# A change to a kernel

A Trainium2 kernel in raw Bass. Each change is traced through the code before it is run; then its result is given, and at the end why.

## The inputs

The reference program's inputs, by name, type and shape:

~~~text
x: float32 [50000, 128]
src: int32 [50000]
dst: int32 [50000]
edge_type_3: int32 [50000]
edge_type_8: int32 [50000]
L0_gnn_Wq: float32 [256, 128]
L0_gnn_bq: float32 [256]
L0_gnn_Wk: float32 [256, 128]
L0_gnn_bk: float32 [256]
L0_gnn_Wv: float32 [256, 128]
L0_gnn_bv: float32 [256]
L0_gnn_edge_emb: float32 [3, 256]
L0_gnn_Wo: float32 [128, 256]
L0_gnn_bo: float32 [128]
L1_gnn_weight: float32 [8, 128, 128]
L1_gnn_self_loop_weight: float32 [128, 128]
L1_gnn_bias: float32 [128]
~~~

## The kernel

This version passes the check below. Parts that the changes do not touch are left out, as marked.

~~~python
import concourse.bass as bass
from concourse import mybir
from contextlib import ExitStack
F32 = mybir.dt.float32
I32 = mybir.dt.int32
ALU = mybir.AluOpType
ACT = mybir.ActivationFunctionType
AX = mybir.AxisListType
P = 128
D = 128
H = 8
DH = 32
HID = H * DH
N = 50000
E = 50000
T3 = 3
R = 8
J = 4
BF16 = mybir.dt.bfloat16
NT = 7
NB = -(-E // (P * J))
COLS = NB * J
ROWS = NB * P * J
EG = 4
G = P // EG
TOK = EG * H
NN = ROWS // (P * NT)
SPLIT = 3
EPS = 1e-5
SCALE = float(DH) ** -0.5
def is_past(b, k):
    return not isinstance(b, int) or b >= k
def exists(b, n=NB):
    return not isinstance(b, int) or 0 <= b < n
def counts(eng, *values):
# ... lines 36 to 41 stand in the diff
    with ctx:
        def sb(name, shape, dt=F32):
            return ctx.enter_context(nc.sbuf_tensor(name, shape, dt))
        def sem(name):
            return ctx.enter_context(nc.semaphore(name))
# ... lines 47 to 52 stand in the diff
        rel_no = sb("rel_no", [P, R], I32)
        part_no = sb("part_no", [P, 1], I32)
        part_f = sb("part_f", [P, 1])
        minus_half = sb("minus_half", [P, 2 * NT])
# ... lines 57 to 67 left out
        TR = SPLIT * T3
# ... lines 69 to 77 left out
        b_self = sb("b_self", [P, D])
        raw = sb("raw", [P, 4, COLS], I32)
        gather_idx = sb("gather_idx", [P, NB, 2 * J], I32)
# ... lines 81 to 88 stand in the diff
        rstd = sb("rstd", [P, 2 * NT])
        nbias = sb("nbias", [P, 2 * NT])
        hg = sb("hg", [P, 2 * J, D])
# ... lines 92 to 94 left out
        k_blk = sb("k_blk", [P, G, J, TOK])
# ... lines 96 to 106 left out
        vT = sb("vT", [P, G * TOK])
        m_strip = sb("m_strip", [P, H, P])
# ... lines 109 to 114 stand in the diff
        count = sb("count", [P, J])
        moved = sb("moved", [P, J])
        s_keys = sb("s_keys", [P, NB, J])
# ... lines 118 to 126 left out
        ps_a = psum[:, 0:1024]
        ps_b = psum[:, 1024:2048]
        ps_c = psum[:, 2048:3072]
        ps_d = psum[:, 3072:3584]
        ps_e = psum[:, 3584:4096]
# ... lines 132 to 135 left out
        loaded = sem("loaded")
        pads_ready = sem("pads_ready")
        const_pool = sem("const_pool")
# ... lines 139 to 141 left out
        x1_set = sem("x1_set")
        prep = sem("prep")
# ... lines 144 to 155 stand in the diff
        hTd_ready = sem("hTd_ready")
        q_psum = sem("q_psum")
# ... lines 158 to 161 left out
        blocks_zero = sem("blocks_zero")
# ... lines 163 to 167 left out
        aT_ready = sem("aT_ready")
        m_psum = sem("m_psum")
# ... lines 170 to 175 stand in the diff
        earlier_ready = sem("earlier_ready")
        count_ready = sem("count_ready")
# ... lines 178 to 180 left out
        o_psum = sem("o_psum")
        o_ready = sem("o_ready")
# ... lines 183 to 196 stand in the diff
        nself = sem("nself")
        nself_out = [sem(f"nself_out{u}") for u in range(2)]
# ... lines 199 to 204 stand in the diff
        rows2_psum = sem("rows2_psum")
        y_psum = sem("y_psum")
# ... lines 207 to 224 left out
        n_x = [piece(big[0], NT * u, NT) for u in range(4)]
        n_h = [piece(big[1], NT * u, NT) for u in range(2)]
        n_out = [piece(big[1], NT * (2 + u), NT) for u in range(2)]
# ... lines 228 to 233 stand in the diff
        r_key = [mx[:, 0:J], den[:, 0:J]]
        r_sum = [summed[:], m_dense[:, 0]]
        r_picked = [own_sc, a_tok, q_tok, v_tok]
# ... lines 237 to 259 stand in the diff
                    sp.wait_ge(o_psum, b)
                sp.wait_ge(m_ready, now)
                for j in range(J):
                    for q in range(4):
                        sp.dma_start(m_dense[DH * q:DH * (q + 1), :, j, :],
                                     m_strip[DH * j:DH * (j + 1), q::4, :]).then_inc(m_moved, 16)
# ... lines 266 to 282 stand in the diff
            sp.wait_ge(added, 16 * J * NB)
# ... lines 284 to 290 left out
            def fin_load(n, u, parts, first):
                if not first:
                    sp.wait_ge(fin_done, n - 1)
                sp.dma_start(f_x[u][0:parts], node_part(x1, n, parts)).then_inc(fin_in[u], 16)
                sp.dma_start(f_agg[u][0:parts], node_part(agg, n, parts)).then_inc(fin_in[u], 16)
            def node_part(t, n, parts):
                return t[bass.ds(n * (P * J), parts * J), :].rearrange("(p k) d -> p k d", k=J)
            def fin_store(n, u, parts):
                sp.wait_ge(fin_done, n + 1)
                sp.dma_start(node_part(out, n, parts), f_out[u][0:parts]).then_inc(fin_out[u], 16)
# ... lines 301 to 314 left out
            for u in range(2):
                sp.wait_ge(fin_out[u], 16 * (NB // 2))
        @block.gpsimd
        def _(pool):
            nc.gpsimd.iota(dump[:], [[0, COLS]], base=N, channel_multiplier=1).then_inc(const_pool, 1)
            nc.gpsimd.iota(col_less_row[:], [[1, P]], base=0, channel_multiplier=-1).then_inc(const_pool, 1)
            nc.gpsimd.iota(edge_of_row[:], [[0, EG]], base=0, channel_multiplier=1).then_inc(const_pool, 1)
            nc.gpsimd.iota(edge_no[:], [[1, EG]], base=0, channel_multiplier=0).then_inc(const_pool, 1)
            nc.gpsimd.iota(rel_no[:], [[1, R]], base=0, channel_multiplier=0).then_inc(const_pool, 1)
# ... lines 324 to 349 stand in the diff
                if is_past(b, 1) or j > 0:
                    pool.wait_ge(added, before)
                nc.gpsimd.indirect_dma_start(
# ... lines 353 to 366 stand in the diff
                    gather(i + 2, (0, 1))
                if add:
                    scatter(i - 3, 2)
                if fetch:
                    gather(i + 2, (2, 3))
                if add:
# ... lines 373 to 405 stand in the diff
                now, before = counts(pool, b + 1, b - 1)
                pool.wait_ge(const_pool, CONSTS)
                pool.wait_ge(g2idx, now)
                if is_past(b, 2):
                    pool.wait_ge(rT_psum, before)
            def scatter2(b, u, j):
                before, = counts(pool, 16 * (J * b + j))
                pool.wait_ge(const_pool, CONSTS)
                if is_past(b, 1) or j > 0:
                    pool.wait_ge(added2, before)
                nc.gpsimd.indirect_dma_start(
                    agg, bass.IndirectOffsetOnAxis(ap=r_idx[u][:, j:j + 1], axis=0),
                    r_sum[u][:, j, :], None, compute_op=ALU.add).then_inc(added2, 16)
            def body2(b, u):
# ... lines 420 to 430 left out
                if exists(b + 2):
# ... lines 432 to 438 stand in the diff
                for j in range(J):
                    gather2(u, u, j)
            with pool.Fori(0, NB - 3, 2) as b:
# ... lines 442 to 446 left out
        def _(dve):
            prep_n = [0]
            def then(ins):
                prep_n[0] += 1
                ins.then_inc(prep, 1)
                dve.wait_ge(prep, prep_n[0])
            nc.vector.memset(zeros[:], 0.0)
            dve.wait_ge(const_pool, CONSTS)
# ... lines 455 to 460 stand in the diff
            then(nc.vector.tensor_scalar(edge_of_row[:], edge_of_row[:], EG - 1, None, ALU.bitwise_and))
# ... lines 462 to 467 stand in the diff
            for s in range(2):
                key = by_batch(raw[:, s, :])
                tab = (src_tab, dst_tab)[s]
                nc.vector.scalar_tensor_tensor(gather_idx[:, :, J * s:J * (s + 1)], key, float(N), key,
                                               ALU.is_lt, ALU.mult)
# ... lines 473 to 478 stand in the diff
                then(nc.vector.tensor_scalar(split_mask[0:rows, 2:3], part_f[0:rows], float(2 * n), None, ALU.is_ge))
                then(nc.vector.tensor_tensor(split_mask[0:rows, 1:2], split_mask[0:rows, 3:4], split_mask[0:rows, 2:3],
                                             ALU.subtract))
                then(nc.vector.tensor_scalar(split_mask[0:rows, 0:1], part_f[0:rows], float(n), None, ALU.is_lt))
            def split(full, parts, rows, part, rest):
                then(nc.vector.tensor_copy(part, full))
                then(nc.vector.tensor_scalar(parts, part, split_mask[0:rows, 0:1], None, ALU.mult))
                last = full
                for n in (1, 2):
# ... lines 488 to 491 left out
                    last = rest
# ... lines 493 to 496 left out
            then(nc.vector.scalar_tensor_tensor(type_of_row[0:TR], type_of_row[0:TR], -float(T3), part_f[0:TR],
                                                ALU.mult, ALU.add))
            dve.wait_ge(type_psum, 1)
            then(nc.vector.tensor_tensor(type_f[:, 0, :], ps_d[0:TR, 0:D], bo3[:], ALU.add))
# ... lines 501 to 526 stand in the diff
                own = own_edge[:].unsqueeze(1).to_broadcast([P, G * H, EG])
                dve.wait_ge(s_psum, b + 1)
                nc.vector.tensor_tensor(ov, sv, own, ALU.mult).then_inc(soft, 1)
            def softmax(b):
# ... lines 531 to 534 left out
                nc.vector.tensor_reduce(sc[:].rearrange("p g h -> p (g h)"), ov, AX.X, ALU.add).then_inc(soft, 1)
# ... lines 536 to 542 left out
                nc.vector.tensor_reduce(den[:], ex[:], AX.X, ALU.add).then_inc(soft, 1)
# ... lines 544 to 549 left out
                nc.vector.tensor_tensor(av, pr[:].rearrange("p g h -> p (g h)").unsqueeze(2).to_broadcast([P, G * H, EG]),
                                        own, ALU.mult).then_inc(soft, 1)
# ... lines 552 to 562 left out
            def stage_edges(b):
# ... lines 564 to 569 stand in the diff
                dve.wait_ge(rows_psum, b + 1)
                if is_past(b, 1):
                    dve.wait_ge(sum_psum, b)
                nc.vector.tensor_tensor(same[:], ps_a[:, 0:512].rearrange("p (j e) -> p j e", j=J),
                                        edge_f[:, 0:J].unsqueeze(2).to_broadcast([P, J, P]), ALU.is_equal
# ... lines 575 to 583 left out
                nc.vector.tensor_reduce(count[:], earlier[:], AX.X, ALU.add).then_inc(count_ready, 1)
# ... lines 585 to 588 left out
                nc.vector.tensor_tensor(s_keys[:, bass.ds(b, 1), :].rearrange("p b j -> p (b j)"), moved[:],
                                        edge_f[:, 0:J], ALU.add).then_inc(key_kept, 1)
            def scatter_rows(b):
# ... lines 592 to 594 left out
                nc.vector.tensor_copy(s_idx[:], s_keys[:, bass.ds(b, 1), :].rearrange("p b j -> p (b j)")
                                      ).then_inc(sidx_ready, 1)
# ... lines 597 to 612 stand in the diff
                    repeats(i - 2)
# ... lines 614 to 650 stand in the diff
                    dve.wait_ge(nself_out[v], n * 8 - 8 * v)
                nc.vector.tensor_tensor(n_out[v], n_self_ps(v), b_self[:].unsqueeze(1).to_broadcast([P, NT, D]),
# ... lines 653 to 663 stand in the diff
                for u in range(4):
                    node_body(n + u, u)
            for n in range(NN, NN + 3):
                node_body(n, n % 4)
            def gather2_rows(b, u):
                if is_past(b, 2):
                    dve.wait_ge(gathered2[u], 16 * J * (b // 2) if isinstance(b, int) else b * 32 - 32 * u)
# ... lines 671 to 673 left out
            def rel_stage(b, u):
# ... lines 675 to 680 stand in the diff
                dve.wait_ge(edge2, b + 1)
                nc.vector.tensor_tensor(hot[u], r_edge[u][:, 2 * J:3 * J].unsqueeze(2).to_broadcast([P, J, R]),
# ... lines 683 to 691 left out
                nc.vector.tensor_tensor(earlier[:], r_same[u][:], lower[:].unsqueeze(1).to_broadcast([P, J, P]),
                                        ALU.mult).then_inc(earlier2, 1)
                dve.wait_ge(earlier2, b + 1)
                nc.vector.tensor_reduce(count[:], earlier[:], AX.X, ALU.add).then_inc(count2, 1)
# ... lines 696 to 749 left out
            def fin(n, u, parts):
# ... lines 751 to 753 left out
                nc.vector.scalar_tensor_tensor(f_out[u][0:parts], f_agg[u][0:parts], 0.0, f_x[u][0:parts],
                                               ALU.max, ALU.add).then_inc(fin_done, 1)
# ... lines 756 to 760 left out
            fin(NB - 2, 0, P)
# ... lines 762 to 767 stand in the diff
            act.dma_start(wo[:], woT.rearrange("(a p) o -> p a o", p=P)).then_inc(loaded, 16)
            act.dma_start(emb[:], embT.rearrange("(a p) t -> p a t", p=P)).then_inc(loaded, 16)
            act.dma_start(bo3[:], bo.rearrange("(a d) -> a d", a=1).to_broadcast([TR, D])).then_inc(loaded, 16)
            act.dma_start(w_rel[:], wrel.rearrange("r d o -> d r o")).then_inc(loaded, 16)
            act.dma_start(w_self[:], wself).then_inc(loaded, 16)
# ... lines 773 to 785 stand in the diff
                    act.wait_ge(added, 16 * J * b)
                nc.scalar.copy(summed[:].rearrange("p j d -> p (j d)"), ps_e[:]).then_inc(sum_ready, 1)
            def exponent(b):
                act.wait_ge(soft, 8 * b + 4)
                nc.scalar.activation(ex[:], cen[:], ACT.Exp, scale=SCALE).then_inc(ex_ready, 1)
# ... lines 791 to 796 left out
            def turned(b):
                act.wait_ge(hT_psum_s, b + 1)
                nc.scalar.copy(hTs[:], ps_d[:]).then_inc(hTs_ready, 1)
                act.wait_ge(hT_psum_d, b + 1)
                nc.scalar.copy(hTd[:], ps_e[:]).then_inc(hTd_ready, 1)
# ... lines 802 to 818 left out
            def edge_out(b):
                act.wait_ge(o_psum, b + 1)
                if is_past(b, 1):
                    act.wait_ge(sum_psum, b)
# ... lines 823 to 844 stand in the diff
            for i in range(3):
# ... lines 846 to 848 left out
            for i in range(NB - 1, NB + 2):
                body(i)
# ... lines 851 to 864 stand in the diff
                        act.wait_ge(nself_psum, n - 2)
                    nc.scalar.copy(n_T[1 - v][:, 0:NT * P], n_T_ps(1 - v)).then_inc(nT_ready, 1)
# ... lines 867 to 872 left out
            def rel_turned(b, u):
# ... lines 874 to 876 left out
                nc.scalar.copy(r_T[u][:], ps_d[:]).then_inc(rT_ready, 1)
# ... lines 878 to 896 left out
        def _(pe):
            pe.wait_ge(loaded, 16 * LOADS)
            pe.wait_ge(const_ready, 1)
            for a in range(2):
                last = nc.tensor.matmul(ps_d[0:TR, 0:D], emb[:, a, :], wo[:, a, :], start=(a == 0), stop=(a == 1))
# ... lines 902 to 908 stand in the diff
                    last = nc.tensor.transpose(ps_d[:, P * j:P * (j + 1)], hg[:, j, :], ident[:])
                last.then_inc(hT_psum_s, 1)
                if is_past(b, 4):
                    pe.wait_ge(sum_ready, b - 3)
                for j in range(J):
                    last = nc.tensor.transpose(ps_e[:, P * j:P * (j + 1)], hg[:, J + j, :], ident[:])
                last.then_inc(hT_psum_d, 1)
            def projection(dest, n, w, cols, done):
                for half in range(2):
# ... lines 918 to 920 left out
                    for h in range(4 * half, 4 * half + 4):
                        for s in range(4):
                            last = nc.tensor.matmul(dest[DH * s:DH * (s + 1), P * h:P * (h + 1)],
# ... lines 924 to 936 left out
            def values(b):
                turned = hTd[:].rearrange("d (j n c e) -> d c n j e", j=J, c=4, e=EG)
                pe.wait_ge(q_ready, b + 1)
                projection(ps_c, 2, wv, lambda c: turned[:, c], v_psum)
            def scores(b):
                now, before = counts(pe, b + 1, b - 2)
# ... lines 943 to 945 left out
                pe.wait_ge(q_ready, now)
                if is_past(b, 3):
                    pe.wait_ge(hot_ready, before)
                for g in range(G):
                    c = g % 4
                    last = nc.tensor.matmul(ps_a[TOK * c:TOK * (c + 1), P * (g // 4):P * (g // 4 + 1)],
                                            q_tok[:, TOK * g:TOK * (g + 1)],
                                            k_blk[:, g].rearrange("p j t -> p (j t)"), start=True, stop=True)
                last.then_inc(s_psum, 1)
            def messages(b):
                turned_all, now = counts(pe, 4 * (b + 1), b + 1)
                pe.wait_ge(const_ready, 1)
                pe.wait_ge(aT_ready, turned_all)
                pe.wait_ge(vT_ready, now)
                for n in range(G):
                    g8, j = n // J, n % J
                    last = nc.tensor.matmul(ps_b[DH * j:DH * (j + 1), P * g8:P * (g8 + 1)],
# ... lines 963 to 979 stand in the diff
                pe.wait_ge(hot_ready, b + 1)
                for j in range(J):
# ... lines 982 to 984 left out
                    last = nc.tensor.matmul(o, type_hot[:, P * j:P * (j + 1)], type_out[:], start=False, stop=True)
                last.then_inc(o_psum, 1)
            def tile_sums(b):
                pe.wait_ge(o_ready, b + 1)
                pe.wait_ge(same_ready, b + 1)
                for j in range(J):
                    last = nc.tensor.matmul(ps_e[:, P * j:P * (j + 1)], same[:, j, :], out_e[:, j, :],
                                            start=True, stop=True)
                last.then_inc(sum_psum, 1)
# ... lines 994 to 1003 stand in the diff
                    keys(i + 1)
# ... lines 1005 to 1013 stand in the diff
            values(0)
# ... lines 1015 to 1018 left out
            for i in range(NB - 1, NB + 2):
                body(i)
# ... lines 1021 to 1027 stand in the diff
                        last = nc.tensor.transpose(n_T_ps(v)[:, P * k:P * (k + 1)], n_h[v][:, k, :], ident[:])
                    last.then_inc(nT_psum, 1)
                if exists(n - 1, NN):
# ... lines 1031 to 1033 left out
                    for k in range(NT):
                        last = nc.tensor.matmul(n_self_ps(1 - v)[:, k, :], n_T[1 - v][:, P * k:P * (k + 1)], w_self[:],
                                                start=True, stop=True)
                    last.then_inc(nself_psum, 1)
# ... lines 1038 to 1043 left out
            def rel_turn(b, u):
                pe.wait_ge(gathered2[u], 16 * J * (b // 2 + 1) if isinstance(b, int) else b * 32 + 64 - 32 * u)
# ... lines 1046 to 1060 stand in the diff
                    pe.wait_ge(rT_ready, b + 1)
                for j in js:
# ... lines 1063 to 1065 left out
                    for a in range(2):
                        last = nc.tensor.matmul(y[:, 512 * a:512 * (a + 1)], r_T[u][:, P * j:P * (j + 1)],
                                                w_rel[:, 4 * a:4 * (a + 1), :].rearrange("p r o -> p (r o)"),
                                                start=True, stop=True)
                    last.then_inc(y_psum, 1)
            def rel_sums(b, u):
# ... lines 1072 to 1075 left out
                for j in range(J):
                    last = nc.tensor.matmul(ps_c[:, P * j:P * (j + 1)], r_same[u][:, j, :], r_sel[u][:, j, :],
# ... lines 1078 to 1098 left out
def kernel(**inputs):
# ... lines 1100 to 1103 left out
    def turned(name):
        return np.ascontiguousarray(np.asarray(inputs[name]).T)
# ... lines 1106 to 1126 left out
~~~

## The check

Each version is built for the chip and then run in the instruction-level simulator with its race detector on. The run must end, and the outputs must be finite and agree with the reference within bounds. A version can fail by a data race, a semaphore race, a deadlock, NaN or inf, wrong values, a read of memory that it has not written, or a refusal by the build. The simulator fills memory that was never written with NaN and refuses most reads of bytes that still belong to an earlier tile.

## Change 1, to the kernel above

~~~diff
--- before.py
+++ after.py
@@ -36,6 +36,7 @@
     return [v if isinstance(v, int) else eng.to_reg(v) for v in values]
 def build(nc, x, src, dst, et3, et8, wqT, bqR, wkT, bkR, wvT, bvR, embT, woT, bo, wrel, wself, bias1, out):
     x1 = nc.dram_tensor("x1", (ROWS, D), F32, kind="Internal").ap()
+    h1 = nc.dram_tensor("h1", (ROWS, D), F32, kind="Internal").ap()
     h2 = nc.dram_tensor("h2", (ROWS, D), F32, kind="Internal").ap()
     agg = nc.dram_tensor("agg", (ROWS, D), F32, kind="Internal").ap()
     ctx = ExitStack()
@@ -47,6 +48,7 @@
         ident = sb("ident", [P, P])
         lower = sb("lower", [P, P])
         col_less_row = sb("col_less_row", [P, P], I32)
+        ident_b = sb("ident_b", [P, P], BF16)
         own_edge = sb("own_edge", [P, EG])
         edge_of_row = sb("edge_of_row", [P, EG], I32)
         edge_no = sb("edge_no", [P, EG], I32)
@@ -81,8 +83,10 @@
         dump = sb("dump", [P, COLS], I32)
         src_tab = sb("src_tab", [P, NB, 3 * J])
         dst_tab = sb("dst_tab", [P, NB, 3 * J])
+        src_parts = sb("src_parts", [P, NB, 3 * J], BF16)
+        dst_parts = sb("dst_parts", [P, NB, 3 * J], BF16)
+        key_bits = sb("key_bits", [P, COLS], I32)
         g_idx = sb("g_idx", [P, 2 * J], I32)
-        xg = sb("xg", [P, 2 * J, D])
         stats = sb("stats", [P, 2 * NT, 6])
         mv = sb("mv", [P, 2 * NT, 2])
         var_e = sb("var_e", [P, 2 * NT])
@@ -109,6 +113,8 @@
         m_dense = sb("m_dense", [P, 2, J, P])
         edge_f = sb("edge_f", [P, 3 * J])
         edge_f2 = sb("edge_f2", [P, 3 * J])
+        edge_p = sb("edge_p", [P, 3 * J], BF16)
+        edge_p2 = sb("edge_p2", [P, 3 * J], BF16)
         same = sb("same", [P, J, P])
         same_b = sb("same_b", [P, J, P])
         earlier = sb("earlier", [P, J, P])
@@ -144,12 +150,6 @@
         block = ctx.enter_context(nc.Block())
         gidx_ready = sem("gidx_ready")
         gathered = sem("gathered")
-        stats_done = sem("stats_done")
-        mv_done = sem("mv_done")
-        var_ready = sem("var_ready")
-        rstd_ready = sem("rstd_ready")
-        nbias_ready = sem("nbias_ready")
-        h_ready = sem("h_ready")
         hT_psum_s = sem("hT_psum_s")
         hT_psum_d = sem("hT_psum_d")
         hTs_ready = sem("hTs_ready")
@@ -170,6 +170,7 @@
         m_ready = sem("m_ready")
         m_moved = sem("m_moved")
         edge_ready = sem("edge_ready")
+        parts_ready = sem("parts_ready")
         rows_psum = sem("rows_psum")
         same_ready = sem("same_ready")
         hot_ready = sem("hot_ready")
@@ -183,14 +184,20 @@
         sum_psum = sem("sum_psum")
         sum_ready = sem("sum_ready")
         added = sem("added")
-        node_in = [sem(f"node_in{u}") for u in range(4)]
-        nstats = sem("nstats")
-        nmv = sem("nmv")
-        nvar = sem("nvar")
-        nrstd = sem("nrstd")
-        nbias_n = sem("nbias_n")
-        nh = sem("nh")
-        nh_out = [sem(f"nh_out{u}") for u in range(2)]
+        class NodeSems:
+            def __init__(self, name):
+                self.loaded = [sem(f"{name}_loaded{u}") for u in range(4)]
+                self.stats = sem(f"{name}_stats")
+                self.mv = sem(f"{name}_mv")
+                self.var = sem(f"{name}_var")
+                self.rstd = sem(f"{name}_rstd")
+                self.bias = sem(f"{name}_bias")
+                self.h = sem(f"{name}_h")
+                self.h_out = [sem(f"{name}_h_out{u}") for u in range(2)]
+        first = NodeSems("first")
+        tail_loaded = sem("tail_loaded")
+        x1_out = [sem(f"x1_out{u}") for u in range(4)]
+        second = NodeSems("second")
         nT_psum = sem("nT_psum")
         nT_ready = sem("nT_ready")
         nself_psum = sem("nself_psum")
@@ -199,6 +206,7 @@
         g2idx = sem("g2idx")
         gathered2 = [sem(f"gathered2_{u}") for u in range(2)]
         edge2 = sem("edge2")
+        parts2 = sem("parts2")
         hot2 = sem("hot2")
         rT_psum = sem("rT_psum")
         rT_ready = sem("rT_ready")
@@ -228,6 +236,7 @@
         n_T = [q_tok, v_tok]
         r_T = [hTs, hTd]
         r_edge = [edge_f, edge_f2]
+        r_parts = [edge_p, edge_p2]
         r_same = [same, same_b]
         r_sel = [out_e, out_b]
         r_idx = [s_idx, s_idx_b]
@@ -237,23 +246,55 @@
         f_x = [piece(big[0], J * u, J) for u in range(2)]
         f_agg = [piece(big[0], J * (2 + u), J) for u in range(2)]
         f_out = [piece(big[1], J * u, J) for u in range(2)]
+        TAIL = (N - (NN - 1) * P * NT) // NT
+        TAIL_ROWS = N - (NN - 1) * P * NT - TAIL * NT
         LOADS = 24
-        PREP_STEPS = 31
+        PREP_STEPS = 35
         CONSTS = 8
         @block.sync
         def _(sp):
-            sp.dma_start(x1[0:N, :].rearrange("(a b) d -> a (b d)", a=80),
-                         x.rearrange("(a b) d -> a (b d)", a=80)).then_inc(x1_set, 16)
+            def node_rows(t, n):
+                return t[bass.ds(n * (P * NT), P * NT), :].rearrange("(p k) d -> p k d", k=NT)
             sp.wait_ge(pads_ready, 1)
-            whole = E // COLS
-            for i, t in enumerate((src, dst, et3, et8)):
-                full = t[0:whole * COLS].rearrange("(p c) -> p c", c=COLS)
-                sp.dma_start(raw[0:112, i, :], full[0:112, :]).then_inc(loaded, 16)
-                sp.dma_start(raw[112:whole, i, :], full[112:whole, :]).then_inc(loaded, 16)
-                sp.dma_start(raw[whole:whole + 1, i, 0:E - whole * COLS],
-                             t[whole * COLS:E].rearrange("(a c) -> a c", a=1)).then_inc(loaded, 16)
             sp.dma_start(x1[N:N + P, :], zeros[:]).then_inc(x1_set, 16)
             sp.dma_start(x1[N + P:ROWS, :], zeros[0:ROWS - N - P, :]).then_inc(x1_set, 16)
+            def load_x(n, u):
+                free, copied = counts(sp, NT * (n - 3), n * 4 - 4 * u)
+                if is_past(n, 4):
+                    sp.wait_ge(first.h, free)
+                    sp.wait_ge(x1_out[u], copied)
+                if isinstance(n, int) and n == NN - 1:
+                    sp.dma_start(n_x[u][TAIL:TAIL + 1, 0:TAIL_ROWS], x[N - TAIL_ROWS:N, :].rearrange(
+                        "(p k) d -> p k d", p=1)).then_inc(tail_loaded, 16)
+                    sp.wait_ge(tail_loaded, 16)
+                    sp.dma_start(n_x[u][0:TAIL], x[n * P * NT:n * P * NT + TAIL * NT, :].rearrange(
+                        "(p k) d -> p k d", k=NT)).then_inc(first.loaded[u], 16)
+                else:
+                    sp.dma_start(n_x[u], node_rows(x, n)).then_inc(first.loaded[u], 16)
+            def store_x(n, u):
+                if isinstance(n, int) and n == NN - 1:
+                    sp.dma_start(x1[n * P * NT:n * P * NT + TAIL * NT, :].rearrange(
+                        "(p k) d -> p k d", k=NT), n_x[u][0:TAIL]).then_inc(x1_out[u], 16)
+                    sp.dma_start(x1[N - TAIL_ROWS:N, :].rearrange(
+                        "(p k) d -> p k d", p=1), n_x[u][TAIL:TAIL + 1, 0:TAIL_ROWS]).then_inc(x1_out[u], 16)
+                else:
+                    sp.dma_start(node_rows(x1, n), n_x[u]).then_inc(x1_out[u], 16)
+            def first_body(n, u):
+                arrived, normal = counts(sp, (n - 2) * 4 + 16 - 4 * ((u + 2) % 4), NT * (n - 1))
+                if exists(n, NN):
+                    load_x(n, u)
+                if exists(n - 2, NN):
+                    sp.wait_ge(first.loaded[(u + 2) % 4], arrived)
+                    store_x(n - 2, (u + 2) % 4)
+                    sp.wait_ge(first.h, normal)
+                    sp.dma_start(node_rows(h1, n - 2), n_h[u % 2]).then_inc(first.h_out[u % 2], 16)
+            for n in range(4):
+                first_body(n, n)
+            with sp.Fori(4, NN - 7, 4) as n:
+                for u in range(4):
+                    first_body(n + u, u)
+            for n in range(NN - 4, NN + 2):
+                first_body(n, n % 4)
             def move_messages(b):
                 now, = counts(sp, b + 1)
                 if is_past(b, 1):
@@ -266,17 +307,15 @@
             move_messages(0)
             with sp.Fori(1, NB) as b:
                 move_messages(b)
-            def node_rows(t, n):
-                return t[bass.ds(n * (P * NT), P * NT), :].rearrange("(p k) d -> p k d", k=NT)
             def node_body(n, u):
                 free, normal, summed_up = counts(sp, NT * (n - 3), NT * (n - 1), n - 3)
                 if exists(n, NN):
                     if is_past(n, 4):
-                        sp.wait_ge(nh, free)
-                    sp.dma_start(n_x[u], node_rows(x1, n)).then_inc(node_in[u], 16)
+                        sp.wait_ge(second.h, free)
+                    sp.dma_start(n_x[u], node_rows(x1, n)).then_inc(second.loaded[u], 16)
                 if exists(n - 2, NN):
-                    sp.wait_ge(nh, normal)
-                    sp.dma_start(node_rows(h2, n - 2), n_h[u % 2]).then_inc(nh_out[u % 2], 16)
+                    sp.wait_ge(second.h, normal)
+                    sp.dma_start(node_rows(h2, n - 2), n_h[u % 2]).then_inc(second.h_out[u % 2], 16)
                 if exists(n - 4, NN):
                     sp.wait_ge(nself, summed_up)
                     sp.dma_start(node_rows(agg, n - 4), n_out[u % 2]).then_inc(nself_out[u % 2], 16)
@@ -324,26 +363,38 @@
             nc.gpsimd.iota(part_no[:], [[0, 1]], base=0, channel_multiplier=1).then_inc(const_pool, 1)
             nc.gpsimd.memset(minus_half[:], -0.5).then_inc(const_pool, 1)
             nc.gpsimd.iota(head_no[:], [[1, 4], [0, P]], base=0, channel_multiplier=0).then_inc(const_pool, 1)
+            pool.wait_ge(const_pool, CONSTS)
+            def node_scale(s, n, u):
+                pool.wait_ge(s.var, n + 1)
+                if is_past(n, 2):
+                    pool.wait_ge(s.h, NT * (n - 1))
+                part = slice(NT * u, NT * (u + 1))
+                nc.gpsimd.tensor_tensor(rstd[:, part], var_e[:, part], minus_half[:, part], ALU.pow
+                                        ).then_inc(s.rstd, 1)
+            def node_scales(s):
+                node_scale(s, 0, 0)
+                node_scale(s, 1, 1)
+                with pool.Fori(2, NN - 1, 2) as n:
+                    for u in range(2):
+                        node_scale(s, n + u, u)
+            node_scales(first)
+            for u in range(4):
+                pool.wait_ge(x1_out[u], 16 * (NN // 4) + (16 if u == 3 else 0))
             nc.gpsimd.memset(flat(k_blk), 0.0).then_inc(blocks_zero, 1)
+            for u in range(2):
+                pool.wait_ge(first.h_out[u], 16 * (NN // 2))
             nc.gpsimd.memset(flat(a_blk), 0.0).then_inc(blocks_zero, 1)
-            pool.wait_ge(const_pool, CONSTS)
-            def norm_scale(b):
-                pool.wait_ge(var_ready, b + 1)
-                if is_past(b, 1):
-                    pool.wait_ge(h_ready, 2 * J * b)
-                nc.gpsimd.tensor_tensor(rstd[:, 0:2 * J], var_e[:, 0:2 * J], minus_half[:, 0:2 * J], ALU.pow
-                                        ).then_inc(rstd_ready, 1)
             def gather(b, slots):
                 for s in slots:
                     nc.gpsimd.indirect_dma_start(
-                        xg[:, s, :], None, x,
+                        hg[:, s, :], None, h1,
                         bass.IndirectOffsetOnAxis(ap=g_idx[:, s:s + 1], axis=0)).then_inc(gathered, 16)
             def gather_may_start(b):
-                now, before = counts(pool, b + 1, 2 * J * b)
+                now, before = counts(pool, b + 1, b)
                 pool.wait_ge(const_pool, CONSTS)
                 pool.wait_ge(gidx_ready, now)
                 if is_past(b, 1):
-                    pool.wait_ge(h_ready, before)
+                    pool.wait_ge(hT_psum_d, before)
             def scatter(b, j):
                 before, = counts(pool, 16 * (J * b + j))
                 pool.wait_ge(const_pool, CONSTS)
@@ -353,14 +404,11 @@
                     x1, bass.IndirectOffsetOnAxis(ap=s_idx[:, j:j + 1], axis=0),
                     summed[:, j, :], None, compute_op=ALU.add).then_inc(added, 16)
             def body(i):
-                add, fetch, norm = exists(i - 3), exists(i + 2), exists(i + 1)
+                add, fetch = exists(i - 3), exists(i + 2)
                 if add:
                     pool.wait_ge(sum_ready, i - 2)
                     pool.wait_ge(sidx_ready, i - 2)
                     scatter(i - 3, 0)
-                if norm:
-                    norm_scale(i + 1)
-                if add:
                     scatter(i - 3, 1)
                 if fetch:
                     gather_may_start(i + 2)
@@ -373,33 +421,20 @@
                     scatter(i - 3, 3)
                 if fetch:
                     gather(i + 2, (4, 5, 6, 7))
-            gather_may_start(0)
-            gather(0, range(2 * J))
-            norm_scale(0)
-            gather_may_start(1)
-            gather(1, range(2 * J))
+            for b in range(2):
+                gather_may_start(b)
+                gather(b, range(2 * J))
             for i in range(3):
                 body(i)
-            pool.wait_ge(x1_set, 48)
+            pool.wait_ge(x1_set, 32)
             with pool.Fori(3, NB - 2) as i:
                 body(i)
             for i in range(NB - 2, NB + 3):
                 body(i)
-            def node_scale(n, u):
-                pool.wait_ge(nvar, n + 1)
-                if is_past(n, 2):
-                    pool.wait_ge(nh, NT * (n - 1))
-                part = slice(NT * u, NT * (u + 1))
-                nc.gpsimd.tensor_tensor(rstd[:, part], var_e[:, part], minus_half[:, part], ALU.pow
-                                        ).then_inc(nrstd, 1)
-            node_scale(0, 0)
-            node_scale(1, 1)
-            with pool.Fori(2, NN - 1, 2) as n:
-                for u in range(2):
-                    node_scale(n + u, u)
+            node_scales(second)
             def gather2(b, u, j):
                 nc.gpsimd.indirect_dma_start(
-                    xg[:, J * u + j, :], None, h2,
+                    hg[:, J * u + j, :], None, h2,
                     bass.IndirectOffsetOnAxis(ap=g_idx[:, J * u + j:J * u + j + 1], axis=0)
                 ).then_inc(gathered2[u], 16)
             def gather2_may_start(b, u):
@@ -432,7 +467,7 @@
                     gather2(b + 2, u, 3)
                 scatter2(b, u, 3)
             for u in range(2):
-                pool.wait_ge(nh_out[u], 16 * (NN // 2))
+                pool.wait_ge(second.h_out[u], 16 * (NN // 2))
                 pool.wait_ge(nself_out[u], 16 * (NN // 2))
             for u in range(2):
                 gather2_may_start(u, u)
@@ -455,6 +490,7 @@
             for i in range(2):
                 nc.vector.tensor_copy(raw[:, i, :], dump[:])
             then(nc.vector.memset(raw[:, 2:4, :], 0))
+            nc.vector.tensor_scalar(ident_b[:], col_less_row[:], 0.0, None, ALU.is_equal)
             nc.vector.tensor_scalar(ident[:], col_less_row[:], 0.0, None, ALU.is_equal).then_inc(pads_ready, 1)
             nc.vector.tensor_scalar(lower[:], col_less_row[:], 0.0, None, ALU.is_lt)
             nc.vector.tensor_copy(part_f[:], part_no[:])
@@ -462,6 +498,36 @@
             nc.vector.tensor_tensor(own_edge[:], edge_of_row[:], edge_no[:], ALU.is_equal)
             nc.vector.tensor_tensor(head_cols[:], edge_of_row[0:BR, 0:1].unsqueeze(2).to_broadcast([BR, 4, P]),
                                     head_no[0:BR], ALU.is_equal).then_inc(const_ready, 1)
+            def node_moments(s, n, u):
+                v = u % 2
+                dve.wait_ge(s.loaded[u], 16 * (n // 4 + 1) if isinstance(n, int) else n * 4 + 16 - 4 * u)
+                if is_past(n, 2):
+                    dve.wait_ge(s.bias, n - 1)
+                for k in range(NT):
+                    nc.vector.bn_stats(stats[:, NT * v + k, :], n_x[u][:, k, :]).then_inc(s.stats, 1)
+                here, = counts(dve, NT * (n + 1))
+                dve.wait_ge(const_pool, CONSTS)
+                dve.wait_ge(s.stats, here)
+                for k in range(NT):
+                    nc.vector.bn_aggr(mv[:, NT * v + k, :], stats[:, NT * v + k, :]).then_inc(s.mv, 1)
+                dve.wait_ge(s.mv, NT * (n + 1))
+                nc.vector.tensor_scalar(var_e[:, NT * v:NT * (v + 1)], mv[:, NT * v:NT * (v + 1), 1], EPS, None,
+                                        ALU.add).then_inc(s.var, 1)
+            def node_bias(s, n, v):
+                dve.wait_ge(s.rstd, n + 1)
+                if is_past(n, 2):
+                    dve.wait_ge(s.h, NT * (n - 1))
+                part = slice(NT * v, NT * (v + 1))
+                nc.vector.scalar_tensor_tensor(nbias[:, part], mv[:, part, 0], -1.0, rstd[:, part],
+                                               ALU.mult, ALU.mult).then_inc(s.bias, 1)
+            def first_body(n, u):
+                node_moments(first, n, u)
+                node_bias(first, n, u % 2)
+            for n in range(4):
+                first_body(n, n)
+            with dve.Fori(4, NN - 3, 4) as n:
+                for u in range(4):
+                    first_body(n + u, u)
             dve.wait_ge(loaded, 16 * LOADS)
             def by_batch(t):
                 return t.rearrange("p (b j) -> p b j", j=J)
@@ -473,6 +539,11 @@
                 nc.vector.tensor_copy(tab[:, :, 0:J], key)
                 nc.vector.tensor_tensor(tab[:, :, J:2 * J], by_batch(dump[:]), key, ALU.subtract)
                 then(nc.vector.tensor_copy(tab[:, :, 2 * J:3 * J], by_batch(raw[:, 2 + s, :])))
+                parts = (src_parts, dst_parts)[s]
+                nc.vector.tensor_copy(parts[:, :, 2 * J:3 * J], by_batch(raw[:, 2 + s, :]))
+                then(nc.vector.tensor_scalar(key_bits[:], raw[:, s, :], 255, None, ALU.bitwise_and))
+                nc.vector.tensor_tensor(parts[:, :, 0:J], key, by_batch(key_bits[:]), ALU.subtract)
+                then(nc.vector.tensor_copy(parts[:, :, J:2 * J], by_batch(key_bits[:])))
             def masks(rows):
                 n = rows // SPLIT
                 then(nc.vector.tensor_scalar(split_mask[0:rows, 3:4], part_f[0:rows], float(n), None, ALU.is_ge))
@@ -501,26 +572,10 @@
             split(type_f[:], type_out[:], TR, split_part[0:TR, 0:1, 0:D], split_rest[0:TR, 0:1, 0:D])
             assert prep_n[0] == PREP_STEPS
             def gather_rows(b):
+                if is_past(b, 1):
+                    dve.wait_ge(gathered, 16 * 2 * J * b)
                 nc.vector.tensor_copy(g_idx[:], gather_idx[:, bass.ds(b, 1), :].rearrange("p b j -> p (b j)")
                                       ).then_inc(gidx_ready, 1)
-            def moments(b):
-                dve.wait_ge(gathered, 16 * 2 * J * (b + 1))
-                for s in range(2 * J):
-                    nc.vector.bn_stats(stats[:, s, :], xg[:, s, :]).then_inc(stats_done, 1)
-                here, before = counts(dve, 2 * J * (b + 1), b)
-                dve.wait_ge(const_pool, CONSTS)
-                dve.wait_ge(stats_done, here)
-                if is_past(b, 1):
-                    dve.wait_ge(nbias_ready, before)
-                for s in range(2 * J):
-                    nc.vector.bn_aggr(mv[:, s, :], stats[:, s, :]).then_inc(mv_done, 1)
-                dve.wait_ge(mv_done, 2 * J * (b + 1))
-                nc.vector.tensor_scalar(var_e[:, 0:2 * J], mv[:, 0:2 * J, 1], EPS, None, ALU.add
-                                        ).then_inc(var_ready, 1)
-            def norm_bias(b):
-                dve.wait_ge(rstd_ready, b + 1)
-                nc.vector.scalar_tensor_tensor(nbias[:, 0:2 * J], mv[:, 0:2 * J, 0], -1.0, rstd[:, 0:2 * J],
-                                               ALU.mult, ALU.mult).then_inc(nbias_ready, 1)
             def scores_first(b):
                 sv = ps_a[:].rearrange("p (n e) -> p n e", e=EG)
                 ov = own_sc[:].rearrange("p (n e) -> p n e", e=EG)
@@ -564,6 +619,8 @@
                 if is_past(b, 1):
                     dve.wait_ge(rows_psum, b)
                     dve.wait_ge(key_kept, b)
+                nc.vector.tensor_copy(edge_p[:], src_parts[:, bass.ds(b, 1), :].rearrange("p b j -> p (b j)")
+                                      ).then_inc(parts_ready, 1)
                 nc.vector.tensor_copy(edge_f[:], src_tab[:, bass.ds(b, 1), :].rearrange("p b j -> p (b j)")
                                       ).then_inc(edge_ready, 1)
             def repeats(b):
@@ -597,16 +654,12 @@
             def body(i):
                 if exists(i - 3):
                     scatter_rows(i - 3)
-                if exists(i + 1):
-                    moments(i + 1)
-                if exists(i + 2):
-                    gather_rows(i + 2)
                 if exists(i - 2):
                     stage_edges(i - 2)
                 if exists(i):
                     scores_first(i)
-                if exists(i + 1):
-                    norm_bias(i + 1)
+                if exists(i + 2):
+                    gather_rows(i + 2)
                 if exists(i):
                     softmax(i)
                 if exists(i - 2):
@@ -614,37 +667,13 @@
                 if exists(i):
                     turn_attention(i)
             gather_rows(0)
-            moments(0)
             gather_rows(1)
-            norm_bias(0)
             for i in range(3):
                 body(i)
             with dve.Fori(3, NB - 2) as i:
                 body(i)
             for i in range(NB - 2, NB + 3):
                 body(i)
-            def node_moments(n, u):
-                v = u % 2
-                dve.wait_ge(node_in[u], 16 * (n // 4 + 1) if isinstance(n, int) else n * 4 + 16 - 4 * u)
-                if is_past(n, 2):
-                    dve.wait_ge(nbias_n, n - 1)
-                for k in range(NT):
-                    nc.vector.bn_stats(stats[:, NT * v + k, :], n_x[u][:, k, :]).then_inc(nstats, 1)
-                here, = counts(dve, NT * (n + 1))
-                dve.wait_ge(const_pool, CONSTS)
-                dve.wait_ge(nstats, here)
-                for k in range(NT):
-                    nc.vector.bn_aggr(mv[:, NT * v + k, :], stats[:, NT * v + k, :]).then_inc(nmv, 1)
-                dve.wait_ge(nmv, NT * (n + 1))
-                nc.vector.tensor_scalar(var_e[:, NT * v:NT * (v + 1)], mv[:, NT * v:NT * (v + 1), 1], EPS, None,
-                                        ALU.add).then_inc(nvar, 1)
-            def node_bias(n, v):
-                dve.wait_ge(nrstd, n + 1)
-                if is_past(n, 2):
-                    dve.wait_ge(nh, NT * (n - 1))
-                part = slice(NT * v, NT * (v + 1))
-                nc.vector.scalar_tensor_tensor(nbias[:, part], mv[:, part, 0], -1.0, rstd[:, part],
-                                               ALU.mult, ALU.mult).then_inc(nbias_n, 1)
             def node_self(n, v):
                 dve.wait_ge(nself_psum, n + 1)
                 if is_past(n, 2):
@@ -653,11 +682,11 @@
                                         ALU.add).then_inc(nself, 1)
             def node_body(n, u):
                 if exists(n, NN):
-                    node_moments(n, u)
+                    node_moments(second, n, u)
                 if exists(n - 3, NN):
                     node_self(n - 3, (u + 1) % 2)
                 if exists(n, NN):
-                    node_bias(n, u % 2)
+                    node_bias(second, n, u % 2)
             for n in range(4):
                 node_body(n, n)
             with dve.Fori(4, NN - 3, 4) as n:
@@ -675,6 +704,8 @@
                 if is_past(b, 2):
                     dve.wait_ge(key2, b - 1)
                     dve.wait_ge(rows2_psum, b - 1)
+                nc.vector.tensor_copy(r_parts[u][:], dst_parts[:, bass.ds(b, 1), :].rearrange("p b j -> p (b j)")
+                                      ).then_inc(parts2, 1)
                 nc.vector.tensor_copy(r_edge[u][:], dst_tab[:, bass.ds(b, 1), :].rearrange("p b j -> p (b j)")
                                       ).then_inc(edge2, 1)
             def rel_repeats(b, u):
@@ -762,6 +793,14 @@
             fin(NB - 1, 1, (N - (NB - 1) * P * J) // J)
         @block.scalar
         def _(act):
+            act.wait_ge(pads_ready, 1)
+            whole = E // COLS
+            for i, t in enumerate((src, dst, et3, et8)):
+                full = t[0:whole * COLS].rearrange("(p c) -> p c", c=COLS)
+                act.dma_start(raw[0:112, i, :], full[0:112, :]).then_inc(loaded, 16)
+                act.dma_start(raw[112:whole, i, :], full[112:whole, :]).then_inc(loaded, 16)
+                act.dma_start(raw[whole:whole + 1, i, 0:E - whole * COLS],
+                              t[whole * COLS:E].rearrange("(a c) -> a c", a=1)).then_inc(loaded, 16)
             act.dma_start(wq[:], wqT).then_inc(loaded, 16)
             act.dma_start(wk[:], wkT).then_inc(loaded, 16)
             act.dma_start(wv[:], wvT).then_inc(loaded, 16)
@@ -773,13 +812,20 @@
             act.dma_start(b_self[:], bias1.rearrange("(a d) -> a d", a=1).to_broadcast([P, D])).then_inc(loaded, 16)
             for n, b in enumerate((bqR, bkR, bvR)):
                 act.dma_start(b_in[:, n, :], b).then_inc(loaded, 16)
-            def normalise(b):
-                act.wait_ge(nbias_ready, b + 1)
-                if is_past(b, 1):
-                    act.wait_ge(hT_psum_d, b)
-                for s in range(2 * J):
-                    nc.scalar.activation(hg[:, s, :], xg[:, s, :], ACT.Relu, scale=rstd[:, s:s + 1],
-                                         bias=nbias[:, s:s + 1]).then_inc(h_ready, 1)
+            def normalise(s, n, u):
+                v = u % 2
+                act.wait_ge(s.bias, n + 1)
+                if is_past(n, 2):
+                    act.wait_ge(s.h_out[v], n * 8 - 8 * v)
+                for k in range(NT):
+                    nc.scalar.activation(n_h[v][:, k, :], n_x[u][:, k, :], ACT.Relu,
+                                         scale=rstd[:, NT * v + k:NT * v + k + 1],
+                                         bias=nbias[:, NT * v + k:NT * v + k + 1]).then_inc(s.h, 1)
+            for n in range(4):
+                normalise(first, n, n)
+            with act.Fori(4, NN - 3, 4) as n:
+                for u in range(4):
+                    normalise(first, n + u, u)
             def tile_sums(b):
                 act.wait_ge(sum_psum, b + 1)
                 if is_past(b, 1):
@@ -823,22 +869,21 @@
                 nc.scalar.copy(out_e[:].rearrange("p j d -> p (j d)"), ps_d[:]).then_inc(o_ready, 1)
             def body(i):
                 if exists(i + 1):
-                    normalise(i + 1)
+                    turned(i + 1)
                 if exists(i):
                     exponent(i)
                 if exists(i - 1):
                     messages(i - 1)
                 if exists(i + 1):
-                    turned(i + 1)
                     keys_and_queries(i + 1)
                 if exists(i - 2):
                     edge_out(i - 2)
-                    tile_sums(i - 2)
                 if exists(i + 1):
                     values(i + 1)
+                if exists(i - 2):
+                    tile_sums(i - 2)
             act.wait_ge(blocks_zero, 2)
             act.wait_ge(loaded, 16 * LOADS)
-            normalise(0)
             turned(0)
             keys_and_queries(0)
             values(0)
@@ -851,14 +896,9 @@
             def node_body(n, u):
                 v = u % 2
                 if exists(n, NN):
-                    act.wait_ge(nbias_n, n + 1)
                     if is_past(n, 2):
-                        act.wait_ge(nh_out[v], n * 8 - 8 * v)
                         act.wait_ge(nT_psum, n - 1)
-                    for k in range(NT):
-                        nc.scalar.activation(n_h[v][:, k, :], n_x[u][:, k, :], ACT.Relu,
-                                             scale=rstd[:, NT * v + k:NT * v + k + 1],
-                                             bias=nbias[:, NT * v + k:NT * v + k + 1]).then_inc(nh, 1)
+                    normalise(second, n, u)
                 if exists(n - 1, NN):
                     act.wait_ge(nT_psum, n)
                     if is_past(n, 3):
@@ -902,7 +942,7 @@
             last.then_inc(type_psum, 1)
             pe.wait_ge(prep, PREP_STEPS)
             def turn(b):
-                pe.wait_ge(h_ready, 2 * J * (b + 1))
+                pe.wait_ge(gathered, 16 * 2 * J * (b + 1))
                 if is_past(b, 4):
                     pe.wait_ge(o_ready, b - 3)
                 for j in range(J):
@@ -963,17 +1003,22 @@
                                             vT[:, TOK * n:TOK * (n + 1)],
                                             a_blk[:, n].rearrange("p c t -> p (c t)"), start=True, stop=True)
                 last.then_inc(m_psum, 1)
+            def key_rows(dest, parts, j):
+                for k in range(2):
+                    last = nc.tensor.matmul(dest, parts[:, J * k + j:J * k + j + 1].to_broadcast([P, P]), ident_b[:],
+                                            start=(k == 0), stop=(k == 1))
+                return last
             def rows(b):
-                pe.wait_ge(edge_ready, b + 1)
+                pe.wait_ge(parts_ready, b + 1)
                 if exists(b + 2):
                     pe.wait_ge(soft, 8 * (b + 2) + 1)
                 elif is_past(b, 1):
                     pe.wait_ge(hot_ready, b)
-                for f in (0, 1):
-                    for j in range(J):
-                        c = 2 * J * f + j
-                        last = nc.tensor.transpose(ps_a[:, 512 * f + P * j:512 * f + P * (j + 1)],
-                                                   edge_f[:, c:c + 1].to_broadcast([P, P]), ident[:])
+                for j in range(J):
+                    key_rows(ps_a[:, P * j:P * (j + 1)], edge_p, j)
+                    last = nc.tensor.matmul(ps_a[:, 512 + P * j:512 + P * (j + 1)],
+                                            edge_p[:, 2 * J + j:2 * J + j + 1].to_broadcast([P, P]), ident_b[:],
+                                            start=True, stop=True)
                 last.then_inc(rows_psum, 1)
             def edge_out(b):
                 pe.wait_ge(m_moved, 256 * (b + 1))
@@ -994,10 +1039,10 @@
             def body(i):
                 if exists(i):
                     scores(i)
+                if exists(i + 1):
+                    turn(i + 1)
                 if exists(i - 1):
                     messages(i - 1)
-                if exists(i + 1):
-                    turn(i + 1)
                 if exists(i - 2):
                     rows(i - 2)
                 if exists(i + 1):
@@ -1005,9 +1050,10 @@
                     queries(i + 1)
                 if exists(i - 2):
                     edge_out(i - 2)
-                    tile_sums(i - 2)
                 if exists(i + 1):
                     values(i + 1)
+                if exists(i - 2):
+                    tile_sums(i - 2)
             turn(0)
             keys(0)
             queries(0)
@@ -1021,7 +1067,7 @@
             def node_body(n, u):
                 v = u % 2
                 if exists(n, NN):
-                    pe.wait_ge(nh, NT * (n + 1))
+                    pe.wait_ge(second.h, NT * (n + 1))
                     if is_past(n, 2):
                         pe.wait_ge(nT_ready, n - 1)
                     for k in range(NT):
@@ -1046,15 +1092,14 @@
                 if is_past(b, 1):
                     pe.wait_ge(rT_ready, b)
                 for j in range(J):
-                    last = nc.tensor.transpose(ps_d[:, P * j:P * (j + 1)], xg[:, J * u + j, :], ident[:])
+                    last = nc.tensor.transpose(ps_d[:, P * j:P * (j + 1)], hg[:, J * u + j, :], ident[:])
                 last.then_inc(rT_psum, 1)
             def rel_rows(b, u):
-                pe.wait_ge(edge2, b + 1)
+                pe.wait_ge(parts2, b + 1)
                 if is_past(b, 1):
                     pe.wait_ge(same2, b)
                 for j in range(J):
-                    last = nc.tensor.transpose(ps_e[:, P * j:P * (j + 1)],
-                                               r_edge[u][:, j:j + 1].to_broadcast([P, P]), ident[:])
+                    last = key_rows(ps_e[:, P * j:P * (j + 1)], r_parts[u], j)
                 last.then_inc(rows2_psum, 1)
             def rel_products(b, u, js):
                 if 0 in js:
~~~

### Trace

1. Hunks in order.
 - `h1` DRAM is added; `ident_b`, `src_parts`, `dst_parts`, `key_bits`, `edge_p`, `edge_p2` are added; `xg` is removed.
 - Semaphores: six norm semaphores go; `parts_ready`, `parts2`, `NodeSems` first and second, `tail_loaded`, `x1_out` come. `PREP_STEPS` goes 31 to 35.
 - Sync: the bulk copy of x into x1 becomes `load_x`/`store_x` through `n_x`, plus an h1 store; the raw loads move to the scalar queue.
 - Pool: `node_scales(first)`, then the memsets of `k_blk` and `a_blk` behind DMA waits; the gathers read h1 into `hg`.
 - Vector: a first node pass; `stage_edges` writes `edge_p` before `edge_f`; per-batch moments go.
 - Scalar: a first `normalise` pass; body order changes.
 - PE: `turn` waits on `gathered`; `rows` and `rel_rows` use bf16 matmuls and wait on `parts_ready`/`parts2`.

2. Sizes. NB = 98, COLS = 392, ROWS = 50176, NN = 50176/896 = 56. TAIL = 720//7 = 102 and TAIL_ROWS = 6. The last node tile, n = 55, uses u = 3. Its partition 102 slot 6 and partitions 103 up keep tile 51's data, so they are written. h1 rows past N get finite values, and `gather_idx` is key times (key < N), so pads read row 0. This closes.

3. Sync loop counts. Trips: 0..3, Fori 4..51, then 52..57. At n = 4, `load_x` waits first.h >= 7 and x1_out[0] >= 16. At n = 55 it waits first.h >= 364, which is tiles 0..51, and x1_out[3] >= 220 - 12 = 208, thirteen stores (3..51). `arrived` at n = 57 is 220 + 16 - 12 = 224, fourteen loads on loaded[3]. `tail_loaded` is awaited before the main tail load is issued. x1_out[3] ends at 15 * 16 = 240, which matches pool's 16 * 14 + 16. The counts agree, with no hang here.

4. Does x1 have all its bytes before the scatter? Pool waits on all x1_out totals and then `x1_set, 32` before i = 3, the first trip that scatters. The two pad DMAs give 32. This closes.

5. Prep steps: two more `then` calls per s, so 4 more, and 31 + 4 = 35. `key_bits` is rewritten for s = 1 only after `then(nc.vector.tensor_copy(parts[:, :, J:2 * J]...` has been awaited. Key minus (key & 255) is a multiple of 256 up to 50176, at most 196 * 256, exact in bf16; the low byte is exact too. Types are small integers. Values are sound.

6. PSUM in `rows`: `key_rows` issues start then accumulate on one 128-column range of the first bank; the type row goes to columns 512 up, another bank. By the Trainium skill's PSUM page, a start clears bits for the whole bank, but each pair is finished before the next start in that bank, so no partial sum is lost. `ident_b` is written before `const_ready`, on which PE waits.

7. `hg` reuse: the gather of b waits `hT_psum_d` >= b, the last transposes of b - 1. `turn` waits all 128 * (b + 1) of `gathered`. h1 is complete through `first.h_out` totals of 16 * 28 each before any gather. `g_idx` is rewritten after `gathered` reaches 128 * b. These close.

8. What guards the storage under `n_x` when pool clears the blocks? The binding of `big` stands in lines left out. `n_x = [piece(big[0], NT * u, NT)...]`, and pool waits for the x1 stores before `memset(flat(k_blk), 0.0)` and for the h1 stores before `memset(flat(a_blk), 0.0)`. That arrangement suggests big[0] lies on `k_blk` and big[1] on `a_blk`, though it is not printed.
 Under that binding, take n = 55. Sync's trip 56 waits first.h >= 7 * 55 = 385, so tiles 0..54 are normalised. Trip 57 waits loaded[3] >= 224 and issues both tail stores, and only afterwards waits first.h >= 392. So x1_out[3] can reach 240 while `normalise(first, 55, 3)` still reads `n_x[3]`. Pool's last `node_scale` waits s.var >= 56 and s.h >= 7 * 54, so it says nothing about tile 55's activations. The memset of `k_blk` then has no wait ordering it after those scalar reads. The waits on h_out, which would cover it, come after that memset. This leaves a write and a read unordered.

9. Is `edge_f` complete when `repeats` reads it? `stage_edges` now issues the `edge_p` copy with `parts_ready`, then the `edge_f` copy with `edge_ready`. PE's `rows` formerly held `pe.wait_ge(edge_ready, b + 1)` and now holds `parts_ready` in its place. `repeats` begins `dve.wait_ge(rows_psum, b + 1)`, then optionally `sum_psum`, and reads `edge_f[:, 0:J]` in the tensor_tensor into `same`. The old chain edge_f, edge_ready, rows_psum is gone; in the last two trips rows_psum now implies only `edge_p`.
 On middle trips softmax lies between and may cover it through its `soft` increments. At i = 98 and 99, `scores_first`, `gather_rows` and `softmax` do not run, and `repeats(96)` follows `stage_edges(96)` with only the PE wait. The Trainium skill's VectorE page says the pipeline drain does not make a same-engine read after write safe. This removed order is visible in the printed lines.

10. The relation phase has `dve.wait_ge(edge2, b + 1)` printed before the hot comparison in that same path, so the matching change there keeps a wait on its own table copy for that read.

11. Weighing: counts, values, bank use and the gather path hold. Two orders are missing: `k_blk` clearing against tile 55's normalisation (under the likely binding), and the read of `edge_f` in the last two trips, where the PE wait no longer covers the copy. Both are unordered accesses to SBUF. The first would be met earlier. The forecast is a data race.

Verdict before the run: it fails with a data race (chance of passing: 12 in 100).

### Result

The version failed with a data race.

~~~text
RaceCondition: Single-core race (core 0)
WRITE(k_blk) without proper synchronization with prior op READ(k_blk) which is Activation instruction #410, but this WRITE is only synchronized with Activation instructions through #409.
Prior Instruction I-2471 : ACT Activation wait:S[first_h_out1]>=R[Activation_tmp_2468] out=[dt.float32@a_blk_set+896:[[4096, 128], [1, 128]]] in=[dt.float32@k_blk_set+2688:[[4096, 128], [1, 128]], dt.float32@nbias_set+7:[[14, 128], [1, 1]], dt.float32@rstd_set+7:[[14, 128], [1, 1]], 0] func=ActivationFunctionType.Relu  update:S[first_h]++1
Current Instruction I-507 :  PL Memset wait:S[x1_out3]>=240 out=[dt.float32@k_blk_set:[[4096, 128], [1, 4096]]] mode=Const constant=0  update:S[blocks_zero]++1
~~~

## Trying a fix

Step 8 found it: Activation #410 (`k_blk_set+2688`, `nbias_set+7`) is tile 55's first activation, and the memset's `x1_out3` wait covers only through #409. The clear needs `first.h` at 392. Step 9's missing order needs `edge_ready` in `repeats`.

~~~diff
--- before.py
+++ after.py
@@ -381,4 +381,5 @@
             for u in range(4):
                 pool.wait_ge(x1_out[u], 16 * (NN // 4) + (16 if u == 3 else 0))
+            pool.wait_ge(first.h, NT * NN)
             nc.gpsimd.memset(flat(k_blk), 0.0).then_inc(blocks_zero, 1)
             for u in range(2):
@@ -625,4 +626,5 @@
                                       ).then_inc(edge_ready, 1)
             def repeats(b):
+                dve.wait_ge(edge_ready, b + 1)
                 dve.wait_ge(rows_psum, b + 1)
                 if is_past(b, 1):
~~~

`first.h` ends at exactly 7 * 56 = 392, and none of its increments depends on the clear, so the memset follows every first-pass activation without a deadlock. `edge_ready` gains one per `stage_edges`, always issued before `repeats`, so b + 1 is reachable. No storage or semaphore is added. The remaining risk is a later race that this early stop hid, in the reordered bodies or in left-out lines. Chance of passing: 77 in 100.

The patched version passed the check.

The run confirms that the patched version passes the check; it was not run on a chip. The patch cures the reported fault by ordering the clear of `k_blk` behind tile 55's activations. It gives up only the overlap of that clear with those activations, since the `a_blk` clear already waited for all of `first.h_out`. The `edge_ready` wait in `repeats` was not tested alone, so the run does not prove that it was needed.

## Why change 1 failed

The rule comes from the code and the message: a store's completion orders that store's read of the buffer and what was ordered before the store, not another engine's read that the store did not wait for.

In the passing kernel `memset(flat(k_blk), 0.0)` came early, and sync loaded `n_x` only after the message loop.

On a chip the memset could zero `n_x[3]` before it is normalised and put wrong rows in `h1` (not run); the Trainium skill's architecture page calls unsynchronised concurrent access a real hazard.

The trace in hindsight. The forecast before the first run was right, and by the real cause. Step 8 decided it, and its arithmetic recounts correctly. Its assumption that `big[0]` lies on `k_blk` rested on left-out lines; the message settles it.

Step 9 named a second missing order, in the last two trips of `repeats`. The message does not report it, and no run shows it separately. The patched version closes it with `dve.wait_ge(edge_ready, b + 1)`. Whether `softmax` covered the middle trips rests on left-out lines.

To carry over. When a change makes one buffer serve two readers and later clears it under another name, check that the clear is ordered after every reader's last trip, by a direct wait or through a chain of waits. The completion of a store covers a compute engine's read of the same bytes only if that read was ordered before the store.
